# Limiting how many mixed-table gathers the Pool queue keeps in flight

A Trainium2 kernel in raw Bass, reviewed for correctness before it was run.

## The reference

~~~python
import numpy as np
import jax
import jax.numpy as jnp
def _softmax(x, axis=-1):
    return jax.nn.softmax(x, axis=axis)
def _gelu(x):
    return jax.nn.gelu(x, approximate=True)
def _silu(x):
    return jax.nn.silu(x)
def _sigmoid(x):
    return jax.nn.sigmoid(x)
def _layernorm(x, axis=-1, eps=1e-05):
    m = jnp.mean(x, axis=axis, keepdims=True)
    v = jnp.var(x, axis=axis, keepdims=True)
    return (x - m) / jnp.sqrt(v + eps)
def _scatter_add(tgt, idx, src, axis=0):
    return tgt.at[idx].add(src)
def _segment_sum(src, seg, n):
    return jax.ops.segment_sum(src, seg, n)
kernel_name = 'mk_dlrm_tower_d1_rec_r8_aaf8be'
def setup_inputs(seed: int=0):
    np.random.seed(seed)
    _w = jnp.asarray
    def _rec_inputs():
        import jax
        import jax.numpy as jnp
        _tk = jax.random.key(seed)
        ids = jnp.stack([jax.random.randint(jax.random.fold_in(_tk, 200 + f), (512,), 0, v, jnp.int32) for f, v in enumerate([1000, 1250, 125000, 12500, 12500, 1000, 1000, 12500, 12500, 1250, 12500, 1250, 12500, 1250, 1250, 1250, 1000, 1000, 1250, 1250, 12500, 1000, 1250, 1250, 12500, 1250])], axis=1)
        tbl_0 = 0.05 * jax.random.normal(jax.random.fold_in(_tk, 500 + 0), (1000, 128), jnp.float32)
        tbl_1 = 0.05 * jax.random.normal(jax.random.fold_in(_tk, 500 + 1), (1250, 128), jnp.float32)
        tbl_2 = 0.05 * jax.random.normal(jax.random.fold_in(_tk, 500 + 2), (125000, 128), jnp.float32)
        tbl_3 = 0.05 * jax.random.normal(jax.random.fold_in(_tk, 500 + 3), (12500, 128), jnp.float32)
        tbl_4 = 0.05 * jax.random.normal(jax.random.fold_in(_tk, 500 + 4), (12500, 128), jnp.float32)
        tbl_5 = 0.05 * jax.random.normal(jax.random.fold_in(_tk, 500 + 5), (1000, 128), jnp.float32)
        tbl_6 = 0.05 * jax.random.normal(jax.random.fold_in(_tk, 500 + 6), (1000, 128), jnp.float32)
        tbl_7 = 0.05 * jax.random.normal(jax.random.fold_in(_tk, 500 + 7), (12500, 128), jnp.float32)
        tbl_8 = 0.05 * jax.random.normal(jax.random.fold_in(_tk, 500 + 8), (12500, 128), jnp.float32)
        tbl_9 = 0.05 * jax.random.normal(jax.random.fold_in(_tk, 500 + 9), (1250, 128), jnp.float32)
        tbl_10 = 0.05 * jax.random.normal(jax.random.fold_in(_tk, 500 + 10), (12500, 128), jnp.float32)
        tbl_11 = 0.05 * jax.random.normal(jax.random.fold_in(_tk, 500 + 11), (1250, 128), jnp.float32)
        tbl_12 = 0.05 * jax.random.normal(jax.random.fold_in(_tk, 500 + 12), (12500, 128), jnp.float32)
        tbl_13 = 0.05 * jax.random.normal(jax.random.fold_in(_tk, 500 + 13), (1250, 128), jnp.float32)
        tbl_14 = 0.05 * jax.random.normal(jax.random.fold_in(_tk, 500 + 14), (1250, 128), jnp.float32)
        tbl_15 = 0.05 * jax.random.normal(jax.random.fold_in(_tk, 500 + 15), (1250, 128), jnp.float32)
        tbl_16 = 0.05 * jax.random.normal(jax.random.fold_in(_tk, 500 + 16), (1000, 128), jnp.float32)
        tbl_17 = 0.05 * jax.random.normal(jax.random.fold_in(_tk, 500 + 17), (1000, 128), jnp.float32)
        tbl_18 = 0.05 * jax.random.normal(jax.random.fold_in(_tk, 500 + 18), (1250, 128), jnp.float32)
        tbl_19 = 0.05 * jax.random.normal(jax.random.fold_in(_tk, 500 + 19), (1250, 128), jnp.float32)
        tbl_20 = 0.05 * jax.random.normal(jax.random.fold_in(_tk, 500 + 20), (12500, 128), jnp.float32)
        tbl_21 = 0.05 * jax.random.normal(jax.random.fold_in(_tk, 500 + 21), (1000, 128), jnp.float32)
        tbl_22 = 0.05 * jax.random.normal(jax.random.fold_in(_tk, 500 + 22), (1250, 128), jnp.float32)
        tbl_23 = 0.05 * jax.random.normal(jax.random.fold_in(_tk, 500 + 23), (1250, 128), jnp.float32)
        tbl_24 = 0.05 * jax.random.normal(jax.random.fold_in(_tk, 500 + 24), (12500, 128), jnp.float32)
        tbl_25 = 0.05 * jax.random.normal(jax.random.fold_in(_tk, 500 + 25), (1250, 128), jnp.float32)
        _rk = jax.random.fold_in(_tk, 7)
        r_bottom_output = -0.000520686 + 1.00062 * jax.random.normal(jax.random.fold_in(_rk, 101), (512, 128), jnp.float32)
        W_top1 = 0.0456912 * jax.random.normal(jax.random.fold_in(_tk, 801), (479, 512), jnp.float32)
        W_top2 = 0.0441942 * jax.random.normal(jax.random.fold_in(_tk, 802), (512, 256), jnp.float32)
        W_top3 = 0.0625 * jax.random.normal(jax.random.fold_in(_tk, 803), (256, 1), jnp.float32)
        b_top1 = jnp.zeros((512,), jnp.float32)
        b_top2 = jnp.zeros((256,), jnp.float32)
        return (r_bottom_output, ids, tbl_0, tbl_1, tbl_2, tbl_3, tbl_4, tbl_5, tbl_6, tbl_7, tbl_8, tbl_9, tbl_10, tbl_11, tbl_12, tbl_13, tbl_14, tbl_15, tbl_16, tbl_17, tbl_18, tbl_19, tbl_20, tbl_21, tbl_22, tbl_23, tbl_24, tbl_25, W_top1, b_top1, W_top2, b_top2, W_top3)
    r_bottom_output, ids, tbl_0, tbl_1, tbl_2, tbl_3, tbl_4, tbl_5, tbl_6, tbl_7, tbl_8, tbl_9, tbl_10, tbl_11, tbl_12, tbl_13, tbl_14, tbl_15, tbl_16, tbl_17, tbl_18, tbl_19, tbl_20, tbl_21, tbl_22, tbl_23, tbl_24, tbl_25, W_top1, b_top1, W_top2, b_top2, W_top3 = _rec_inputs()
    def _L0_rec_setup():
        import jax, jax.numpy as jnp
        import numpy as np
        NUM_FEATURES = 27
        _TRIU_I, _TRIU_J = np.triu_indices(NUM_FEATURES, k=1)
        key = jax.random.key(seed)
        k1, k2 = jax.random.split(key)
        bottom_output = jax.random.normal(k1, (2048, 128), dtype=jnp.float32)
        embeddings = jax.random.normal(k2, (2048, 26, 128), dtype=jnp.float32)
        return {'bottom_output': bottom_output, 'embeddings': embeddings}
    _L0_rec_all = _L0_rec_setup()
    _L0_rec_in = {k: v for k, v in _L0_rec_all.items() if k in ()}
    del _L0_rec_all
    return {'r_bottom_output': r_bottom_output, 'ids': ids, 'tbl_0': tbl_0, 'tbl_1': tbl_1, 'tbl_2': tbl_2, 'tbl_3': tbl_3, 'tbl_4': tbl_4, 'tbl_5': tbl_5, 'tbl_6': tbl_6, 'tbl_7': tbl_7, 'tbl_8': tbl_8, 'tbl_9': tbl_9, 'tbl_10': tbl_10, 'tbl_11': tbl_11, 'tbl_12': tbl_12, 'tbl_13': tbl_13, 'tbl_14': tbl_14, 'tbl_15': tbl_15, 'tbl_16': tbl_16, 'tbl_17': tbl_17, 'tbl_18': tbl_18, 'tbl_19': tbl_19, 'tbl_20': tbl_20, 'tbl_21': tbl_21, 'tbl_22': tbl_22, 'tbl_23': tbl_23, 'tbl_24': tbl_24, 'tbl_25': tbl_25, 'W_top1': W_top1, 'b_top1': b_top1, 'W_top2': W_top2, 'b_top2': b_top2, 'W_top3': W_top3}
def reference(r_bottom_output, ids, tbl_0, tbl_1, tbl_2, tbl_3, tbl_4, tbl_5, tbl_6, tbl_7, tbl_8, tbl_9, tbl_10, tbl_11, tbl_12, tbl_13, tbl_14, tbl_15, tbl_16, tbl_17, tbl_18, tbl_19, tbl_20, tbl_21, tbl_22, tbl_23, tbl_24, tbl_25, W_top1, b_top1, W_top2, b_top2, W_top3):
    import jax
    import jax.numpy as jnp
    def _L0_rec_ref(bottom_output, embeddings):
        import jax, jax.numpy as jnp
        import numpy as np
        NUM_FEATURES = 27
        _TRIU_I, _TRIU_J = np.triu_indices(NUM_FEATURES, k=1)
        all_emb = jnp.concatenate([bottom_output[:, None, :], embeddings], axis=1)
        gram = jnp.einsum('bfd,bgd->bfg', all_emb, all_emb)
        return gram[:, _TRIU_I, _TRIU_J]
    e = jnp.stack([tbl_0[ids[:, 0]], tbl_1[ids[:, 1]], tbl_2[ids[:, 2]], tbl_3[ids[:, 3]], tbl_4[ids[:, 4]], tbl_5[ids[:, 5]], tbl_6[ids[:, 6]], tbl_7[ids[:, 7]], tbl_8[ids[:, 8]], tbl_9[ids[:, 9]], tbl_10[ids[:, 10]], tbl_11[ids[:, 11]], tbl_12[ids[:, 12]], tbl_13[ids[:, 13]], tbl_14[ids[:, 14]], tbl_15[ids[:, 15]], tbl_16[ids[:, 16]], tbl_17[ids[:, 17]], tbl_18[ids[:, 18]], tbl_19[ids[:, 19]], tbl_20[ids[:, 20]], tbl_21[ids[:, 21]], tbl_22[ids[:, 22]], tbl_23[ids[:, 23]], tbl_24[ids[:, 24]], tbl_25[ids[:, 25]]], axis=1)
    z = _L0_rec_ref(r_bottom_output, e)
    z = z.reshape(z.shape[0], -1)
    h = jnp.concatenate([z, r_bottom_output], axis=1)
    h = jnp.maximum(h @ W_top1 + b_top1, 0.0)
    h = jnp.maximum(h @ W_top2 + b_top2, 0.0)
    y = h @ W_top3
    return y
_drawn_inputs = setup_inputs
def setup_inputs(seed=0):
    import zlib
    import numpy as np
    out = dict(_drawn_inputs(seed))
    spreads = {'b_top1': (0.0, 0.1), 'b_top2': (0.0, 0.1)}
    factors = {}
    for name, (base, spread) in spreads.items():
        noise = np.random.default_rng([zlib.crc32(name.encode()), seed]).standard_normal(out[name].shape)
        drawn = base * np.exp(spread * noise) if base else spread * noise
        out[name] = jnp.asarray(drawn.astype(out[name].dtype))
    for name, factor in factors.items():
        out[name] = (out[name] * factor).astype(out[name].dtype)
    return out
~~~

## The kernel before

This version passed the check below.

~~~python
from contextlib import ExitStack
import numpy as np
import concourse.bass as bass
from concourse import mybir
F32 = mybir.dt.float32
F32R = mybir.dt.float32r
I32 = mybir.dt.int32
ALU = mybir.AluOpType
ACT = mybir.ActivationFunctionType
P = 128
BATCH = 512
TILES = BATCH // P
ROWS_OF = [1000, 1250, 125000, 12500, 12500, 1000, 1000, 12500, 12500, 1250, 12500, 1250, 12500,
           1250, 1250, 1250, 1000, 1000, 1250, 1250, 12500, 1000, 1250, 1250, 12500, 1250]
TABLES = len(ROWS_OF)
FEATURES = TABLES + 1
SLOTS = 28
QUAD = 4
QUADS = P // QUAD
MIXED_PER_SAMPLE = 16
SIDES = 2
BY_SIZE = sorted(range(TABLES), key=lambda f: ROWS_OF[f])
LOOKUP = BY_SIZE[:TABLES - MIXED_PER_SAMPLE - SIDES]
SIDE = BY_SIZE[len(LOOKUP):len(LOOKUP) + SIDES]
MIXED = BY_SIZE[len(LOOKUP) + SIDES:]
SLOT_TABLES = [None] + SIDE + LOOKUP + MIXED
FIRST_LOOKUP = 1 + SIDES
FIRST_MIXED = FIRST_LOOKUP + len(LOOKUP)
TABLE_PARTS, WIDE_PARTS = 125, 112
CHUNKS_OF = [ROWS_OF[f] // TABLE_PARTS for f in LOOKUP]
MOST_CHUNKS = max(CHUNKS_OF)
CHUNK_KINDS = sorted(set(CHUNKS_OF))
FIRST_CHUNK = [sum(CHUNKS_OF[:i]) for i in range(len(LOOKUP) + 1)]
RAW_RING = 3
SCALAR_CHUNKS_OF = [1] * len(LOOKUP)
SCALAR_CHUNKS = max(SCALAR_CHUNKS_OF)
VECTOR_CHUNKS_OF = [c - s for c, s in zip(CHUNKS_OF, SCALAR_CHUNKS_OF)]
FIRST_SCALAR = [sum(SCALAR_CHUNKS_OF[:i]) for i in range(len(LOOKUP) + 1)]
FIRST_VECTOR = [sum(VECTOR_CHUNKS_OF[:i]) for i in range(len(LOOKUP) + 1)]
FIRST_START = 1 + len(CHUNK_KINDS)
ONE_HOT_RING = 4
WARM_UPS = 14
BANK = 512
GATHER_QUADS = P // MIXED_PER_SAMPLE // QUAD
GATHERS = BATCH // QUAD // GATHER_QUADS
TILE_GATHERS = GATHERS // TILES
FULL = 4
GATHERS_OF = [FULL] * (GATHERS // FULL - 1) + [3, 1]
BLOCKS = len(GATHERS_OF)
FIRST_GATHER = [sum(GATHERS_OF[:b]) for b in range(BLOCKS + 1)]
SPAN = 13
OTHERS = FEATURES - 1
ROWS = SLOTS * OTHERS
PARTS = [(0, 4), (4, 8), (8, 12), (12, 17)]
EARLY_PARTS = 2
LATE_BLOCK = 9
LATE_ORDER = "ot m ot m oo m to to m oo to m o to m t o t m m oo"
HIDDEN1, HIDDEN2 = 512, 256
OUTS1, OUTS2 = HIDDEN1 // P, HIDDEN2 // P
OUTS = OUTS1 + OUTS2 + 1
PER_CHUNK = 4
SPARE = P - PER_CHUNK * OTHERS
PAIR_LOADS = [(0, OTHERS * i, i, OTHERS, 3, PER_CHUNK, FEATURES) for i in range(PER_CHUNK)]
PAIR_LOADS += [(0, PER_CHUNK * OTHERS, SPAN - 1, SPARE, 1, 0, FEATURES),
               (1, PER_CHUNK * OTHERS, SPAN - 1 + SPARE * FEATURES, OTHERS - SPARE, 1, 0, FEATURES),
               (2, PER_CHUNK * OTHERS, SPAN, SPAN, 1, 0, 1)]
LAST_PART = len(PARTS) - 1
POOL_STORES, POOL_LOADS = [QUAD - 1], PAIR_LOADS[-2:]
CHUNK_ROWS = [P, PER_CHUNK * OTHERS + OTHERS - SPARE, PER_CHUNK * OTHERS + SPAN]
PAIR_CHUNKS = len(CHUNK_ROWS)
CHUNK_START = [sum(CHUNK_ROWS[:c]) for c in range(PAIR_CHUNKS + 1)]
PAIRS = CHUNK_START[-1]
TURN_BANKS, PRODUCT_BANKS, LAYER_BANKS = [0, 1], [2, 3, 4, 5], [6, 7]
def tile_of(b):
    return FIRST_GATHER[b] // TILE_GATHERS
def quads_of(b):
    first = FIRST_GATHER[b] - tile_of(b) * TILE_GATHERS
    return slice(first * GATHER_QUADS, (first + GATHERS_OF[b]) * GATHER_QUADS)
GROUPS = []
for tile in range(TILES):
    GROUPS.append(("side", tile))
    GROUPS += [("block", b) for b in range(BLOCKS) if tile_of(b) == tile]
def group_of(b):
    return GROUPS.index(("block", b))
def plan():
    steps, turned = [], 0
    def turn_up_to(n):
        nonlocal turned
        while turned <= min(n, len(GROUPS) - 1):
            steps.append(("turn", turned))
            turned += 1
    for i in range(len(LOOKUP)):
        steps.append(("lookup", i))
        if i >= 2:
            turn_up_to(i - 2)
    turn_up_to(len(LOOKUP) - 2)
    for b in range(LATE_BLOCK):
        turn_up_to(group_of(b + 1))
        steps.append(("multiply", b))
    late = {"t": ("turn", turned), "m": ("multiply", LATE_BLOCK), "o": ("output", 0)}
    for letter in LATE_ORDER.replace(" ", ""):
        steps.append(late[letter])
        late[letter] = (late[letter][0], late[letter][1] + 1)
    assert [n for _, n in late.values()] == [len(GROUPS), BLOCKS, EARLY_PARTS * OUTS]
    steps += [("layers", p) for p in range(EARLY_PARTS, len(PARTS))]
    return steps
PLAN = plan()
LAST_LOOKUP = PLAN.index(("lookup", len(LOOKUP) - 1))
COPIER = [1 if PLAN.index(("turn", n)) <= LAST_LOOKUP else n % 2 for n in range(len(GROUPS))]
def copies(n):
    return COPIER[:n + 1].count(COPIER[n])
def layer_turns(n):
    return n // 2 + 1
def bank_of(n):
    part, k = divmod(n, OUTS)
    if part < EARLY_PARTS:
        return LAYER_BANKS[n % 2]
    return (PRODUCT_BANKS + LAYER_BANKS + TURN_BANKS)[k]
def bank_user(n):
    return max((m for m in range(n) if bank_of(m) == bank_of(n)), default=None)
def columns_of(p):
    first, end = PARTS[p]
    return slice(*(FIRST_GATHER[b] * GATHER_QUADS * QUAD for b in (first, end)))
def width(p):
    return columns_of(p).stop - columns_of(p).start
def tile_and_quads(p):
    first, end = PARTS[p]
    return tile_of(first), slice(quads_of(first).start, quads_of(end - 1).stop)
def hardware_stores(p):
    return [j for j in range(QUAD) if p < LAST_PART or j not in POOL_STORES]
def sync_loads(p):
    return [load for load in PAIR_LOADS if p < LAST_PART or load not in POOL_LOADS]
def pair_order():
    number = {}
    for f in range(FEATURES):
        for g in range(f + 1, FEATURES):
            number[f, g] = len(number)
    feature = [0] + [f + 1 for f in SLOT_TABLES[1:]]
    order = np.zeros(PAIRS, np.int64)
    for chunk, part, row, rows, chunks, chunk_step, step in PAIR_LOADS:
        for c in range(chunks):
            for r in range(rows):
                f, g = divmod(row + c * chunk_step + r * step, OTHERS)
                f, g = feature[f], feature[g + 1]
                order[CHUNK_START[chunk + c] + part + r] = number[min(f, g), max(f, g)]
    assert sorted(order) == list(range(len(number)))
    return order
def dlrm_tower(nc, dense, side_ids, side_tables, lookup_ids, lookup_tables, mixed_ids, mixed_table, starts,
               w1, b1, w2, b2, w3, out):
    with ExitStack() as ctx:
        def sb(name, shape, dt=F32):
            return ctx.enter_context(nc.sbuf_tensor(name, shape, dt))
        def psum(name, shape):
            return ctx.enter_context(nc.psum_tensor(name, shape, F32))
        def sem(name):
            return ctx.enter_context(nc.semaphore(name))
        starts_sb = sb("starts_sb", [P, FIRST_START + FIRST_SCALAR[-1]])
        mixed_ids_sb = sb("mixed_ids_sb", [P, GATHERS], I32)
        mixed_rows_sb = sb("mixed_rows_sb", [P, GATHERS], I32)
        side_ids_sb = sb("side_ids_sb", [P, TILES, SIDES], I32)
        lookup_ids_sb = sb("lookup_ids_sb", [P, RAW_RING, BATCH], I32)
        identity = sb("identity", [P, P])
        side_sb = sb("side_sb", [P, TILES, SIDES, P])
        mixed_sb = sb("mixed_sb", [P, GATHERS, P])
        raw = sb("raw", [P, RAW_RING, MOST_CHUNKS, P])
        high = sb("high", [P, 2, MOST_CHUNKS, P], F32R)
        low = sb("low", [P, 2, MOST_CHUNKS, P], F32R)
        one_hot = sb("one_hot", [P, ONE_HOT_RING, BATCH], F32R)
        scalar_one_hot = sb("scalar_one_hot", [P, 2, SCALAR_CHUNKS, BATCH], F32R)
        distance = sb("distance", [P, BATCH])
        turned = sb("turned", [P, TILES, QUADS, QUAD, SLOTS])
        dense_turned = sb("dense_turned", [P, BATCH])
        products = sb("products", [QUAD * SLOTS, 2, QUAD, OTHERS, QUADS])
        pairs = sb("pairs", [P, PAIR_CHUNKS, BATCH])
        w1_sb = sb("w1_sb", [P, PAIR_CHUNKS + 1, HIDDEN1])
        w2_sb = sb("w2_sb", [P, OUTS1, HIDDEN2])
        w3_sb = sb("w3_sb", [P, OUTS2])
        b1_sb = sb("b1_sb", [P, OUTS1])
        b2_sb = sb("b2_sb", [P, OUTS2])
        hidden1 = sb("hidden1", [P, OUTS1, P])
        hidden2 = sb("hidden2", [P, OUTS2, P])
        y_sb = sb("y_sb", [1, BATCH])
        products_dram = nc.dram_tensor("products_dram", (ROWS * BATCH,), F32, kind="Internal").ap()
        banks = psum("banks", [P, 8, BANK])
        turn_ps = banks[:, TURN_BANKS[0]:TURN_BANKS[-1] + 1, :].rearrange("p b (k d) -> p b k d", k=QUAD)
        product_ps = banks[:, PRODUCT_BANKS[0]:PRODUCT_BANKS[-1] + 1, :].rearrange(
            "p (two b) (k d) -> p two b k d", two=2, d=P)
        lookup_ps = banks[:, LAYER_BANKS[0]:LAYER_BANKS[-1] + 1, :]
        starts_in, mixed_ids_in, side_ids_in = sem("starts_in"), sem("mixed_ids_in"), sem("side_ids_in")
        lookup_ids_in = [sem(f"lookup_ids_in_{i}") for i in range(len(LOOKUP))]
        table_in = [sem(f"table_in_{i}") for i in range(len(LOOKUP))]
        dense_in, dense_spread, w1_in, w2_in, small_in = sem("dense_in"), sem("dense_spread"), sem("w1_in"), sem("w2_in"), sem("small_in")
        ones_set, identity_set, padding_set = sem("ones_set"), sem("identity_set"), sem("padding_set")
        mixed_rows_set = sem("mixed_rows_set")
        side_gathered = [sem(f"side_gathered_{t}") for t in range(TILES)]
        mixed_gathered = [sem(f"mixed_gathered_{b}") for b in range(BLOCKS)]
        high_set, low_set = sem("high_set"), sem("low_set")
        one_hot_set, scalar_one_hot_set, distance_set = sem("one_hot_set"), sem("scalar_one_hot_set"), sem("distance_set")
        chunk_used = sem("chunk_used")
        lookup_copied = sem("lookup_copied")
        group_turned = sem("group_turned")
        copied = [sem("copied_by_vector"), sem("copied_by_scalar")]
        block_multiplied = sem("block_multiplied")
        kept = [sem("kept_by_vector"), sem("kept_by_scalar")]
        stored = [sem(f"stored_{p}") for p in range(len(PARTS))]
        pairs_in = [sem(f"pairs_in_{p}") for p in range(len(PARTS))]
        stored_by_pool, pairs_in_by_pool = sem("stored_by_pool"), sem("pairs_in_by_pool")
        layer_done = sem("layer_done")
        layer_taken = [sem("layer_taken_by_vector"), sem("layer_taken_by_scalar")]
        y_stored = sem("y_stored")
        block = ctx.enter_context(nc.Block())
        def store_part(eng, p, samples, signal):
            for keeper in kept:
                eng.wait_ge(keeper, PARTS[p][1])
            t, quads = tile_and_quads(p)
            n = quads.stop - quads.start
            start = ROWS * columns_of(p).start
            for j in samples:
                eng.dma_start(
                    bass.AP(products_dram.tensor, start + j * n,
                            [[OTHERS * width(p), SLOTS], [width(p), OTHERS], [1, n]]),
                    products[j * SLOTS:(j + 1) * SLOTS, t % 2, j, :, quads]).then_inc(signal, 16)
        def load_part(eng, p, loads, signal):
            eng.wait_ge(stored[p], 16 * len(hardware_stores(p)))
            if p == LAST_PART:
                eng.wait_ge(stored_by_pool, 16 * len(POOL_STORES))
            start = ROWS * columns_of(p).start
            for chunk, part, row, rows, chunks, chunk_step, step in loads:
                eng.dma_start(pairs[part:part + rows, chunk:chunk + chunks, columns_of(p)],
                              bass.AP(products_dram.tensor, start + row * width(p),
                                      [[step * width(p), rows], [chunk_step * width(p), chunks], [1, width(p)]])
                              ).then_inc(signal, 16)
        @block.gpsimd
        def _(pool):
            pool.memset(identity[:], 1.0).then_inc(ones_set, 1)
            pool.wait_ge(ones_set, 1)
            pool.affine_select(out=identity[:], in_=identity[:], compare_op=ALU.is_equal, fill=0.0, base=0,
                               pattern=[[-1, P]], channel_multiplier=1).then_inc(identity_set, 1)
            for t in range(TILES):
                if t == 0:
                    pool.wait_ge(side_ids_in, 16)
                for i in range(SIDES):
                    pool.indirect_dma_start(
                        side_sb[:, t, i, :], None, side_tables[i],
                        bass.IndirectOffsetOnAxis(ap=side_ids_sb[:, t, i:i + 1], axis=0),
                    ).then_inc(side_gathered[t], 16)
                if t == 0:
                    pool.wait_ge(mixed_rows_set, 1)
                for b in [b for b in range(BLOCKS) if tile_of(b) == t]:
                    for n in range(FIRST_GATHER[b], FIRST_GATHER[b + 1]):
                        pool.indirect_dma_start(
                            mixed_sb[:, n, :], None, mixed_table,
                            bass.IndirectOffsetOnAxis(ap=mixed_rows_sb[:, n:n + 1], axis=0),
                        ).then_inc(mixed_gathered[b], 16)
            store_part(pool, LAST_PART, POOL_STORES, stored_by_pool)
            load_part(pool, LAST_PART, POOL_LOADS, pairs_in_by_pool)
        @block.sync
        def _(sp):
            def load_table(i):
                for first, end in ((0, WIDE_PARTS), (WIDE_PARTS, TABLE_PARTS)):
                    sp.dma_start(raw[first:end, i % RAW_RING, 0:CHUNKS_OF[i], :].rearrange("p c d -> p (c d)"),
                                 lookup_tables[i].rearrange("(p c) d -> p (c d)", p=TABLE_PARTS)[first:end, :]
                                 ).then_inc(table_in[i], 16)
            def load_lookup_ids(i):
                sp.dma_start(lookup_ids_sb[:, i % RAW_RING, :], lookup_ids[i:i + 1, :].to_broadcast([P, BATCH])
                             ).then_inc(lookup_ids_in[i], 16)
            sp.dma_start(mixed_ids_sb[:], mixed_ids).then_inc(mixed_ids_in, 16)
            sp.dma_start(side_ids_sb[:].rearrange("p t i -> p (t i)"), side_ids).then_inc(side_ids_in, 16)
            load_table(0)
            load_lookup_ids(0)
            sp.dma_start(dense_turned[:], dense).then_inc(dense_in, 16)
            for i in range(1, RAW_RING):
                load_table(i)
                load_lookup_ids(i)
            for i in range(RAW_RING, len(LOOKUP)):
                sp.wait_ge(high_set, i - RAW_RING + 1)
                sp.wait_ge(low_set, i - RAW_RING + 1)
                load_table(i)
                sp.wait_ge(one_hot_set, FIRST_VECTOR[i - RAW_RING + 1])
                sp.wait_ge(distance_set, FIRST_SCALAR[i - RAW_RING + 1])
                load_lookup_ids(i)
            for c, rows in enumerate(CHUNK_ROWS + [P]):
                start = sum(CHUNK_ROWS[:c])
                sp.dma_start(w1_sb[0:rows, c, :], w1[start:start + rows, :]).then_inc(w1_in, 16)
            sp.dma_start(w2_sb[:], w2.rearrange("(c p) n -> p c n", p=P)).then_inc(w2_in, 16)
            sp.dma_start(w3_sb[:], w3).then_inc(small_in, 16)
            sp.dma_start(b1_sb[:], b1).then_inc(small_in, 16)
            sp.dma_start(b2_sb[:], b2).then_inc(small_in, 16)
            for p in range(len(PARTS)):
                if p < LAST_PART:
                    store_part(sp, p, hardware_stores(p), stored[p])
                load_part(sp, p, sync_loads(p), pairs_in[p])
            for which in range(2):
                n = len(PARTS) * OUTS - 1 - which
                sp.wait_ge(layer_taken[n % 2], layer_turns(n))
            sp.dma_start(out, y_sb[:]).then_inc(y_stored, 16)
            sp.wait_ge(y_stored, 16)
        @block.tensor
        def _(pe):
            def lookup(i):
                pe.wait_ge(high_set, i + 1)
                pe.wait_ge(low_set, i + 1)
                if i >= 2:
                    pe.wait_ge(lookup_copied, i - 1)
                for c in range(CHUNKS_OF[i]):
                    if c < VECTOR_CHUNKS_OF[i]:
                        n = FIRST_VECTOR[i] + c
                        pe.wait_ge(one_hot_set, n + 1)
                        columns = one_hot[0:TABLE_PARTS, n % ONE_HOT_RING, :]
                    else:
                        k = c - VECTOR_CHUNKS_OF[i]
                        pe.wait_ge(scalar_one_hot_set, FIRST_SCALAR[i] + k + 1)
                        columns = scalar_one_hot[0:TABLE_PARTS, i % 2, k, :]
                    pe.matmul(lookup_ps[:, i % 2, :], high[0:TABLE_PARTS, i % 2, c, :], columns,
                              start=(c == 0), stop=False)
                    last = pe.matmul(lookup_ps[:, i % 2, :], low[0:TABLE_PARTS, i % 2, c, :], columns,
                                     start=False, stop=(c == CHUNKS_OF[i] - 1))
                    last.then_inc(chunk_used, 1)
            def turn(n):
                kind, m = GROUPS[n]
                if kind == "side":
                    pe.wait_ge(side_gathered[m], 16 * SIDES)
                    sources = [side_sb[:, m, i, :] for i in range(SIDES)]
                else:
                    pe.wait_ge(mixed_gathered[m], 16 * GATHERS_OF[m])
                    sources = [mixed_sb[:, i, :] for i in range(FIRST_GATHER[m], FIRST_GATHER[m + 1])]
                if n >= 2:
                    pe.wait_ge(copied[COPIER[n - 2]], copies(n - 2))
                for k, source in enumerate(sources):
                    last = pe.transpose(turn_ps[:, n % 2, k, :], source, identity[:])
                last.then_inc(group_turned, 1)
            def multiply(b):
                t, quads, half = tile_of(b), quads_of(b), GATHERS_OF[b] * GATHER_QUADS // 2
                if b == 0:
                    pe.wait_ge(padding_set, 1)
                    pe.wait_ge(dense_spread, 1)
                    pe.wait_ge(lookup_copied, len(LOOKUP))
                if b == 0 or tile_of(b - 1) < t:
                    side = GROUPS.index(("side", t))
                    pe.wait_ge(copied[COPIER[side]], copies(side))
                pe.wait_ge(copied[COPIER[group_of(b)]], copies(group_of(b)))
                if b >= 2:
                    for keeper in kept:
                        pe.wait_ge(keeper, b - 1)
                for k in range(2 * half):
                    q = quads.start + k
                    last = pe.matmul(product_ps[0:QUAD * SLOTS, b % 2, k // half, k % half, 0:QUAD * OTHERS],
                                     turned[:, t, q, :, :].rearrange("p j f -> p (j f)"),
                                     turned[:, t, q, :, 1:FEATURES], start=True, stop=True)
                last.then_inc(block_multiplied, 1)
            def out(n, rows=P):
                return banks[0:rows, bank_of(n), 0:width(n // OUTS)]
            def open_bank(n):
                if bank_user(n) is not None:
                    pe.wait_ge(layer_taken[bank_user(n) % 2], layer_turns(bank_user(n)))
                elif bank_of(n) in TURN_BANKS:
                    group = len(GROUPS) - 2 + (len(GROUPS) + bank_of(n)) % 2
                    pe.wait_ge(copied[COPIER[group]], copies(group))
                elif bank_of(n) in PRODUCT_BANKS:
                    for keeper in kept:
                        pe.wait_ge(keeper, BLOCKS)
            def await_taken(n):
                pe.wait_ge(layer_taken[n % 2], layer_turns(n))
            def await_pairs(p):
                pe.wait_ge(pairs_in[p], 16 * len(sync_loads(p)))
                if p == LAST_PART:
                    pe.wait_ge(pairs_in_by_pool, 16 * len(POOL_LOADS))
            def add_dense(n):
                p, h = divmod(n, OUTS)
                t, quads = tile_and_quads(p)
                samples = dense_turned[:, t * P:(t + 1) * P].rearrange("d (j q) -> d j q", j=QUAD)[:, :, quads]
                pe.matmul(out(n).rearrange("h (j q) -> h j q", j=QUAD), w1_sb[:, PAIR_CHUNKS, h * P:(h + 1) * P],
                          samples, start=True, stop=False)
            def add_pairs(n):
                p, h = divmod(n, OUTS)
                for c, rows in enumerate(CHUNK_ROWS):
                    last = pe.matmul(out(n), w1_sb[0:rows, c, h * P:(h + 1) * P], pairs[0:rows, c, columns_of(p)],
                                     start=False, stop=(c == PAIR_CHUNKS - 1))
                return last
            def add_hidden1(n, c):
                p, k = divmod(n, OUTS)
                h = k - OUTS1
                return pe.matmul(out(n), w2_sb[:, c, h * P:(h + 1) * P], hidden1[:, c, 0:width(p)],
                                 start=(c == 0), stop=(c == OUTS1 - 1))
            def y(n):
                p = n // OUTS
                for c in range(OUTS2):
                    await_taken(p * OUTS + OUTS1 + c)
                    last = pe.matmul(out(n, 1), w3_sb[:, c:c + 1], hidden2[:, c, 0:width(p)],
                                     start=(c == 0), stop=(c == OUTS2 - 1))
                return last
            def output(n):
                p, k = divmod(n, OUTS)
                open_bank(n)
                if k < OUTS1:
                    add_dense(n)
                    await_pairs(p)
                    last = add_pairs(n)
                elif k < OUTS1 + OUTS2:
                    for c in range(OUTS1):
                        await_taken(p * OUTS + c)
                        last = add_hidden1(n, c)
                else:
                    last = y(n)
                last.then_inc(layer_done, 1)
            def layers(p):
                first = p * OUTS
                for n in range(first, first + OUTS1):
                    open_bank(n)
                    add_dense(n)
                await_pairs(p)
                for n in range(first, first + OUTS1):
                    add_pairs(n).then_inc(layer_done, 1)
                for n in range(first + OUTS1, first + OUTS1 + OUTS2):
                    open_bank(n)
                    for c in range(OUTS1 - 1):
                        await_taken(first + c)
                        add_hidden1(n, c)
                await_taken(first + OUTS1 - 1)
                for n in range(first + OUTS1, first + OUTS1 + OUTS2):
                    add_hidden1(n, OUTS1 - 1).then_inc(layer_done, 1)
                open_bank(first + OUTS - 1)
                y(first + OUTS - 1).then_inc(layer_done, 1)
            pe.wait_ge(identity_set, 1)
            for _ in range(WARM_UPS):
                pe.matmul(turn_ps[:, 0, 0, :], identity[:], identity[:], start=True, stop=True)
            for step, n in PLAN:
                if step == "lookup":
                    lookup(n)
                elif step == "turn":
                    turn(n)
                elif step == "multiply":
                    multiply(n)
                elif step == "output":
                    if n == 0:
                        pe.wait_ge(dense_in, 16)
                        pe.wait_ge(w1_in, 16 * (PAIR_CHUNKS + 1))
                        pe.wait_ge(w2_in, 16)
                        pe.wait_ge(small_in, 16 * 3)
                    output(n)
                else:
                    layers(n)
        def copy_group(copy, eng, which, n):
            if COPIER[n] != which:
                return
            kind, m = GROUPS[n]
            eng.wait_ge(group_turned, n + 1)
            if kind == "side":
                copy(turned[:, m, :, :, 1:FIRST_LOOKUP].rearrange("p q j f -> p f j q"),
                     turn_ps[:, n % 2, 0:SIDES, :].rearrange("p f (j q) -> p f j q", j=QUAD)
                     ).then_inc(copied[which], 1)
            else:
                copy(turned[:, tile_of(m), quads_of(m), :, FIRST_MIXED:FEATURES],
                     turn_ps[:, n % 2, 0:GATHERS_OF[m], :].rearrange("p i (q j f) -> p (i q) j f", q=GATHER_QUADS,
                                                                     j=QUAD)
                     ).then_inc(copied[which], 1)
        def keep(copy, eng, which, b):
            t, half = tile_of(b), GATHERS_OF[b] * GATHER_QUADS // 2
            eng.wait_ge(block_multiplied, b + 1)
            if t >= 2 and tile_of(b - 1) < t:
                eng.wait_ge(stored[t - 2], 16 * len(hardware_stores(t - 2)))
            q = quads_of(b).start + which * half
            copy(products[:, t % 2, :, :, q:q + half].rearrange("p j g q -> p q (j g)"),
                 product_ps[0:QUAD * SLOTS, b % 2, which, 0:half, 0:QUAD * OTHERS]
                 ).then_inc(kept[which], 1)
        def take_output(copy, relu, eng, which, n):
            if n % 2 != which:
                return
            p, k = divmod(n, OUTS)
            eng.wait_ge(layer_done, n + 1)
            source = banks[:, bank_of(n), 0:width(p)]
            if k < OUTS1:
                done = relu(hidden1[:, k, 0:width(p)], source, b1_sb[:, k:k + 1])
            elif k < OUTS1 + OUTS2:
                done = relu(hidden2[:, k - OUTS1, 0:width(p)], source, b2_sb[:, k - OUTS1:k - OUTS1 + 1])
            else:
                t, quads = tile_and_quads(p)
                done = copy(y_sb[:, t * P:(t + 1) * P].rearrange("o (j q) -> o j q", j=QUAD)[:, :, quads],
                            source[0:1, :].rearrange("o (j q) -> o j q", j=QUAD))
            done.then_inc(layer_taken[which], 1)
        @block.vector
        def _(dve):
            def relu(dst, src, bias):
                return dve.tensor_scalar(dst, src, bias, 0.0, ALU.add, ALU.max)
            def make_one_hot(i, c):
                n = FIRST_VECTOR[i] + c
                if n >= ONE_HOT_RING:
                    table = max(m for m in range(i + 1) if FIRST_VECTOR[m] <= n - ONE_HOT_RING)
                    dve.wait_ge(chunk_used, FIRST_CHUNK[table] + n - ONE_HOT_RING - FIRST_VECTOR[table] + 1)
                kind = 1 + CHUNK_KINDS.index(CHUNKS_OF[i])
                dve.tensor_scalar(one_hot[0:TABLE_PARTS, n % ONE_HOT_RING, :],
                                  lookup_ids_sb[0:TABLE_PARTS, i % RAW_RING, :],
                                  float(-c), starts_sb[0:TABLE_PARTS, kind:kind + 1],
                                  ALU.add, ALU.is_equal).then_inc(one_hot_set, 1)
            def make_one_hots(i):
                dve.wait_ge(lookup_ids_in[i], 16)
                make_one_hot(i, 0)
                dve.wait_ge(table_in[i], 16 * 2)
                dve.wait_ge(high_set, i + 1)
                if i >= 2:
                    dve.wait_ge(chunk_used, FIRST_CHUNK[i - 1])
                size = (slice(0, TABLE_PARTS), slice(0, CHUNKS_OF[i]))
                dve.tensor_tensor(low[size[0], i % 2, size[1], :], raw[size[0], i % RAW_RING, size[1], :],
                                  high[size[0], i % 2, size[1], :].bitcast(F32), ALU.subtract
                                  ).then_inc(low_set, 1)
                for c in range(1, VECTOR_CHUNKS_OF[i]):
                    make_one_hot(i, c)
            dve.memset(turned[:, :, :, :, FEATURES:SLOTS].rearrange("p t q j f -> p (t q j) f"), 0.0
                       ).then_inc(padding_set, 1)
            dve.wait_ge(mixed_ids_in, 16)
            dve.wait_ge(starts_in, 16)
            dve.tensor_scalar(mixed_rows_sb[:], mixed_ids_sb[:], starts_sb[:, 0:1], None, ALU.add
                              ).then_inc(mixed_rows_set, 1)
            for step, n in PLAN:
                if step == "lookup":
                    make_one_hots(n)
                elif step == "turn":
                    copy_group(dve.tensor_copy, dve, 0, n)
                elif step == "multiply":
                    keep(dve.tensor_copy, dve, 0, n)
                elif step == "output":
                    if n == 0:
                        dve.wait_ge(small_in, 16 * 3)
                    take_output(dve.tensor_copy, relu, dve, 0, n)
                else:
                    for k in range(OUTS):
                        take_output(dve.tensor_copy, relu, dve, 0, n * OUTS + k)
        @block.scalar
        def _(act):
            def relu(dst, src, bias):
                return act.activation(dst, src, ACT.Relu, bias=bias)
            def round_table(i):
                act.wait_ge(table_in[i], 16 * 2)
                if i >= 2:
                    act.wait_ge(chunk_used, FIRST_CHUNK[i - 1])
                act.copy(high[0:TABLE_PARTS, i % 2, 0:CHUNKS_OF[i], :],
                         raw[0:TABLE_PARTS, i % RAW_RING, 0:CHUNKS_OF[i], :]).then_inc(high_set, 1)
            def make_one_hots(i):
                act.wait_ge(lookup_ids_in[i], 16)
                if i >= 2:
                    act.wait_ge(chunk_used, FIRST_CHUNK[i - 1])
                for k in range(SCALAR_CHUNKS_OF[i]):
                    n = FIRST_SCALAR[i] + k
                    if n >= 1:
                        act.wait_ge(scalar_one_hot_set, n)
                    act.activation(distance[0:TABLE_PARTS, :], lookup_ids_sb[0:TABLE_PARTS, i % RAW_RING, :],
                                   ACT.Square, bias=starts_sb[0:TABLE_PARTS, FIRST_START + n:FIRST_START + n + 1]
                                   ).then_inc(distance_set, 1)
                    act.wait_ge(distance_set, n + 1)
                    act.activation(scalar_one_hot[0:TABLE_PARTS, i % 2, k, :], distance[0:TABLE_PARTS, :],
                                   ACT.Relu, bias=1.0, scale=-1.0).then_inc(scalar_one_hot_set, 1)
            def copy_lookup(i):
                act.wait_ge(chunk_used, FIRST_CHUNK[i + 1])
                act.copy(turned[:, :, :, :, FIRST_LOOKUP + i].rearrange("p t q j -> p t j q"),
                         lookup_ps[:, i % 2, :].rearrange("p (t j q) -> p t j q", t=TILES, j=QUAD)
                         ).then_inc(lookup_copied, 1)
            act.dma_start(starts_sb[:], starts).then_inc(starts_in, 16)
            round_table(0)
            act.wait_ge(starts_in, 16)
            make_one_hots(0)
            round_table(1)
            make_one_hots(1)
            act.wait_ge(dense_in, 16)
            act.copy(turned[:, :, :, :, 0].rearrange("p t q j -> p t j q"),
                     dense_turned[:].rearrange("p (t j q) -> p t j q", t=TILES, j=QUAD)).then_inc(dense_spread, 1)
            for step, n in PLAN:
                if step == "lookup":
                    copy_lookup(n)
                    if n + 2 < len(LOOKUP):
                        round_table(n + 2)
                        make_one_hots(n + 2)
                elif step == "turn":
                    copy_group(act.copy, act, 1, n)
                elif step == "multiply":
                    keep(act.copy, act, 1, n)
                    if n == BLOCKS - 1:
                        store_part(act, LAST_PART, hardware_stores(LAST_PART), stored[LAST_PART])
                elif step == "output":
                    if n == 0:
                        act.wait_ge(small_in, 16 * 3)
                    take_output(act.copy, relu, act, 1, n)
                else:
                    for k in range(OUTS):
                        take_output(act.copy, relu, act, 1, n * OUTS + k)
def kernel(**inputs):
    import numpy as np
    import concourse.bacc as bacc
    from concourse import mybir
    from concourse.bass_utils import run_bass_kernel_spmd
    nc = bacc.Bacc("TRN2", target_bir_lowering=False, num_devices=1)
    arrays = {}
    def arg(name, array):
        arrays["in_" + name] = a = np.ascontiguousarray(array)
        return nc.dram_tensor("in_" + name, a.shape, mybir.dt.from_np(a.dtype), kind="ExternalInput").ap()
    def columns(v):
        return np.asarray(v).reshape(-1, P).T
    ids = np.asarray(inputs["ids"])
    tables = [np.asarray(inputs[f"tbl_{f}"]) for f in range(TABLES)]
    mixed_ids = ids[:, MIXED].reshape(TILES, QUAD, TILE_GATHERS, GATHER_QUADS, MIXED_PER_SAMPLE)
    mixed_ids = mixed_ids.transpose(3, 1, 4, 0, 2).reshape(P, GATHERS)
    side_ids = ids[:, SIDE].reshape(TILES, P, SIDES).transpose(1, 0, 2).reshape(P, TILES * SIDES)
    starts = np.zeros((P, FIRST_START + FIRST_SCALAR[-1]), np.float32)
    table_start = [sum(ROWS_OF[f] for f in MIXED[:i]) for i in range(MIXED_PER_SAMPLE)]
    starts[:, 0] = np.tile(np.array(table_start), GATHER_QUADS * QUAD)
    for k, chunks in enumerate(CHUNK_KINDS):
        starts[:, 1 + k] = np.arange(P) * chunks
    for i, chunks in enumerate(CHUNKS_OF):
        for k in range(SCALAR_CHUNKS_OF[i]):
            starts[:, FIRST_START + FIRST_SCALAR[i] + k] = -(np.arange(P) * chunks + VECTOR_CHUNKS_OF[i] + k)
    w1 = np.asarray(inputs["W_top1"])
    w1 = np.concatenate([w1[:PAIRS][pair_order()], w1[PAIRS:]])
    out = nc.dram_tensor("out_y", (1, BATCH), F32, kind="ExternalOutput").ap()
    dlrm_tower(
        nc, arg("dense", np.asarray(inputs["r_bottom_output"]).T),
        arg("side_ids", side_ids), [arg(f"tbl_{f}", tables[f]) for f in SIDE],
        arg("lookup_ids", ids[:, LOOKUP].T), [arg(f"tbl_{f}", tables[f]) for f in LOOKUP],
        arg("mixed_ids", mixed_ids), arg("mixed_table", np.concatenate([tables[f] for f in MIXED])),
        arg("starts", starts), arg("w1", w1), arg("b1", columns(inputs["b_top1"])),
        arg("w2", inputs["W_top2"]), arg("b2", columns(inputs["b_top2"])),
        arg("w3", columns(inputs["W_top3"])), out)
    result = run_bass_kernel_spmd(nc, [arrays], core_ids=[0])
    return np.asarray(result.results[0]["out_y"]).reshape(BATCH, 1)
~~~

## The change

The Pool engine issues 64 indirect gathers from the concatenated mixed table, and previously it issued them as fast as its queue allowed. The change paces them: before gather `n` is issued, Pool waits until gather `n - FLIGHT` has completed, so that at most two mixed gathers are outstanding. It reuses the per-block semaphores `mixed_gathered[b]` for this, finding the block with `block_of_gather` and computing the count that the earlier gather's completion should bring. The data layout and all consumers stay as they were.

~~~diff
--- before.py
+++ after.py
@@ -70,8 +70,11 @@
 PAIR_CHUNKS = len(CHUNK_ROWS)
 CHUNK_START = [sum(CHUNK_ROWS[:c]) for c in range(PAIR_CHUNKS + 1)]
 PAIRS = CHUNK_START[-1]
 TURN_BANKS, PRODUCT_BANKS, LAYER_BANKS = [0, 1], [2, 3, 4, 5], [6, 7]
+FLIGHT = 2
+def block_of_gather(n):
+    return max(b for b in range(BLOCKS) if FIRST_GATHER[b] <= n)
 def tile_of(b):
     return FIRST_GATHER[b] // TILE_GATHERS
 def quads_of(b):
     first = FIRST_GATHER[b] - tile_of(b) * TILE_GATHERS
@@ -247,8 +250,11 @@
                 if t == 0:
                     pool.wait_ge(mixed_rows_set, 1)
                 for b in [b for b in range(BLOCKS) if tile_of(b) == t]:
                     for n in range(FIRST_GATHER[b], FIRST_GATHER[b + 1]):
+                        if n >= FLIGHT:
+                            earlier = block_of_gather(n - FLIGHT)
+                            pool.wait_ge(mixed_gathered[earlier], 16 * (n - FLIGHT - FIRST_GATHER[earlier] + 1))
                         pool.indirect_dma_start(
                             mixed_sb[:, n, :], None, mixed_table,
                             bass.IndirectOffsetOnAxis(ap=mixed_rows_sb[:, n:n + 1], axis=0),
                         ).then_inc(mixed_gathered[b], 16)
~~~

## The check

The check is the build for the chip, then a run in the instruction-level simulator with its race detector on. The run must end, and the outputs must be finite and agree with the reference within bounds. The ways it can end:

A. it passes
B. a data race: two accesses to the same memory (SBUF, PSUM or DRAM) that nothing orders, a PSUM bank conflict among them
C. a semaphore race: a wait that different increments can meet, or an increment or clear that is not ordered with a wait and can change what the wait sees
D. deadlock or hang: instructions wait on each other for ever, whether the build finds the cycle, the simulator stops, or the run times out
E. NaN or inf turns up in an output or on the way
F. wrong values: finite, but they differ from the reference by more than the check allows
G. a read of memory that was never written or still holds another tile's data, or an access out of bounds
H. the build refuses the kernel: no space, an operand or instruction that the hardware rules do not allow, or a check of the builder such as low-precision accumulation
I. the chip stops the program with an error

## The review, before the run

**Sizes.** `GATHER_QUADS` is 128 // 16 // 4 = 2 and `GATHERS` is 64. `GATHERS_OF` is fifteen 4s, then 3 and 1, so `BLOCKS` is 17 and `FIRST_GATHER` runs 0, 4, …, 60, 63, 64. `block_of_gather(n)` returns the right block for every `n` from 0 to 61. `FIRST_GATHER` has one more entry than there are blocks, but the range stops at `BLOCKS`.

**Liveness.** Gather `n` waits only for gather `n - 2`, which the same Pool program issued earlier. The awaited value, `16 * (n - FLIGHT - FIRST_GATHER[earlier] + 1)`, never exceeds the block's total of `16 * GATHERS_OF[earlier]`. Nothing clears these semaphores. The side gathers of later tiles sit between blocks on their own semaphores. No cycle arises, so a deadlock is unlikely.

**Data.** Each gather writes its own slice `mixed_sb[:, n, :]`, which is never reused. TensorE reads it after `pe.wait_ge(mixed_gathered[m], 16 * GATHERS_OF[m])`. That is the full total of the block's semaphore, so it can only be met when all the block's gathers have landed. `mixed_rows_sb` is set before the first gather through `mixed_rows_set`. The new waits protect no bytes, so even an early release cannot give wrong values, NaN or a stale read.

**PSUM, layouts and numerics.** These are untouched: turn banks, product banks, layer banks and the `copied`, `kept` and `layer_taken` counts are as in the passing version. No allocation was added.

**The new waits (least trusted).** All gathers of one block increment one semaphore by 16 each.
- At `n = 2`, Pool waits for `mixed_gathered[0] >= 16`. Gathers 0 and 1 have both been issued, both increment that semaphore, and nothing has waited for either. The wait is meant to mean that gather 0 is done. Sixteen increments may instead be a mixture, such as nine from gather 0 and seven from gather 1.
- At `n = 3` the wait is for 32. Gather 2 was issued just before, and it increments the same semaphore.
- At `n = 4` the wait is for 48 while gather 3 may be in flight, again on the same semaphore.
- At `n = 5` the target is 64, the block's full total, and this is sound.
- From `n = 6` the pattern repeats with block 1. In every block of four, three of the four waits are for a partial count. At `n = 63` the wait is `mixed_gathered[15] >= 32` with gather 62 possibly outstanding.

Sharing the Pool queue does not help. The Trainium skill's page "DMA: Bandwidth & Descriptors" says that a DMA's increment of 16 is made of separate increments from engines that finish independently. It adds that two DMAs in flight on one semaphore can pass an intermediate wait before the earlier one has landed. Its rule is one semaphore per in-flight slot.

The rest of the kernel has no such intermediate wait on a DMA semaphore. `table_in[i]`, `side_gathered[t]`, `w1_in`, `small_in`, `stored[p]` and `pairs_in[p]` are each awaited only at their full total. `lookup_ids_in` has one semaphore per load. The intermediate counts elsewhere, such as `chunk_used`, come from a single compute engine in program order. The new line is the first wait for a partial count of a DMA semaphore with another increment in flight.

A race detector that treats DMA completions as unordered should report this at `n = 2`, although no data depends on it. The remaining doubt is whether it treats one software queue as completing in order, in which case the kernel passes. Two semaphores alternating by `n % FLIGHT` would be sound, since each would have only one gather outstanding at a time.

Chances: A 21%, B 3%, C 71%, D 2%, E 0.5%, F 0.5%, G 0.5%, H 1%, I 0.5%.

Forecast: C

## The result

The version failed with a semaphore race.

~~~text
SemaphoreRace: Pool (I-71) waits for semaphore $132 mixed_gathered_0 >= 16, which can be met by Pool (I-65) (incremented it to 16) and also by Pool (I-68) (incremented it to 32): on hardware the wait may pass after either.
~~~

## The repair

A later version passed the same check. Against the failing version:

~~~diff
--- before.py
+++ after.py
@@ -71,9 +71,6 @@
 CHUNK_START = [sum(CHUNK_ROWS[:c]) for c in range(PAIR_CHUNKS + 1)]
 PAIRS = CHUNK_START[-1]
 TURN_BANKS, PRODUCT_BANKS, LAYER_BANKS = [0, 1], [2, 3, 4, 5], [6, 7]
-FLIGHT = 2
-def block_of_gather(n):
-    return max(b for b in range(BLOCKS) if FIRST_GATHER[b] <= n)
 def tile_of(b):
     return FIRST_GATHER[b] // TILE_GATHERS
 def quads_of(b):
@@ -251,13 +248,11 @@
                     pool.wait_ge(mixed_rows_set, 1)
                 for b in [b for b in range(BLOCKS) if tile_of(b) == t]:
                     for n in range(FIRST_GATHER[b], FIRST_GATHER[b + 1]):
-                        if n >= FLIGHT:
-                            earlier = block_of_gather(n - FLIGHT)
-                            pool.wait_ge(mixed_gathered[earlier], 16 * (n - FLIGHT - FIRST_GATHER[earlier] + 1))
                         pool.indirect_dma_start(
                             mixed_sb[:, n, :], None, mixed_table,
                             bass.IndirectOffsetOnAxis(ap=mixed_rows_sb[:, n:n + 1], axis=0),
                         ).then_inc(mixed_gathered[b], 16)
+                        pool.engine_nop()
             store_part(pool, LAST_PART, POOL_STORES, stored_by_pool)
             load_part(pool, LAST_PART, POOL_LOADS, pairs_in_by_pool)
         @block.sync
~~~

## Which parts matter

Each of these was run through the same check:

- only the part of the repair at lines 254 to 256 (from `if n >= FLIGHT:`) of the failing version: passed the check
- only the part of the repair at lines 261 to 261 (from `store_part(pool, LAST_PART, POOL_STORES, stored_by_pool)`) of the failing version: failed with a semaphore race, as before

## Why

**The lines.** The failing version adds this before each mixed gather:

`pool.wait_ge(mixed_gathered[earlier], 16 * (n - FLIGHT - FIRST_GATHER[earlier] + 1))`

The gathers of block `b` all end in `.then_inc(mixed_gathered[b], 16)`. One semaphore therefore counts up to four gathers, and the new line mostly waits for part of that total.

**The message, counted out.** It names `mixed_gathered_0 >= 16`. Block 0 holds gathers 0 to 3, and only `n = 2` asks for 16 on it, since `2 - 2 - 0 + 1` is 1. In program order Pool issues gather 0, then gather 1, then this wait. `FLIGHT = 2` means that no wait precedes the first two. The only increments of that semaphore issued so far belong to gathers 0 and 1. In the tool's count they bring it to 16 and to 32, which fits I-65 and I-68, with I-71 as the wait.

The wait is meant to say that gather 0 has finished. Each gather's 16 is made of separate increments from engines that finish independently, so the first sixteen to arrive may be a mixture of gather 0's and gather 1's. The tool says so: "on hardware the wait may pass after either". Being issued from one queue did not count as an order between the two gathers' increments at this wait.

The same form recurs at later trips. Of the 62 waits (`n = 2` to 63), 15 ask for a block's full total and 47 for a partial one. The tool reported only the one above.

**What the repair does.** Removing the three lines from `if n >= FLIGHT:` passed when run alone, so they carry the fault and their removal is sufficient. The added `pool.engine_nop()`, run alone with the waits still in place, failed with a semaphore race as before, so it does not help against this fault. Deleting `FLIGHT` and `block_of_gather` is tidying: the passing run of the wait's removal left both definitions in place.

**Cure or silence.** The removal cures the race, because the ambiguous wait no longer exists. It also gives up the limit of two outstanding gathers. No data needed that limit. Each gather fills its own `mixed_sb[:, n, :]`, and TensorE waits for `16 * GATHERS_OF[m]`, a total that is reached only when every gather of the block has finished. The version before the change had no limit either and passed.

**Not settled.** No run shows whether `engine_nop` paces the gathers, or what the limit would have gained. A limit that keeps the wait was not run. One candidate is to wait for an earlier block's full total, `16 * GATHERS_OF[b]`, before starting a later block. That total cannot be met by a mixture of unfinished gathers, though the limit becomes coarser than two.

## On a chip

The early pass is real on a chip by the Trainium skill's page "DMA: Bandwidth & Descriptors", which says that a wait for an intermediate count can pass before the earlier of two DMAs sharing a semaphore has landed. By the code, the harm here would be only a looser limit than intended: no buffer depends on these waits, so the outputs should not change. No chip run is shown.

## The review in hindsight

The forecast was right. The deciding step was the count at `n = 2`: "Gathers 0 and 1 have both been issued, both increment that semaphore, and nothing has waited for either." That is the wait and the pair of increments the tool reported. Keeping the data question apart ("The new waits protect no bytes") gave reason to put little weight on a data race or wrong values.

The doubt left open, whether one software queue counts as completing in order, was settled by the message for this wait: the queue did not order the two gathers' increments.

One gap is in the suggested alternative, two semaphores alternating by `n % FLIGHT`. TensorE waits on `mixed_gathered[m]` per block, and each gather is shown with a single `then_inc`. Moving the increments to two other semaphores would mean rewriting that consumer wait too, which the review did not say. The alternative was not run.

## What to carry to other kernels

When a wait is added on a DMA semaphore that already serves another reader, list every increment of it that may have been issued by that moment, landed or not. If the awaited value is less than their total, the wait may not identify which transfer finished, even when one queue issued them all. Wait for the full total, or give each in-flight slot its own semaphore, as the Trainium skill's DMA page advises. A wait that protects no data is still checked: here it alone failed a kernel whose consumer waits were sound.
